# Reordering of the Vector and Scalar engine streams in the pipelined main loop: interleaved layernorm, equality and gate work, a different row split, and a shorter Vector tail

A Trainium2 kernel in raw Bass, reviewed for correctness before it was run.

## The reference

~~~python
import numpy as np
import jax
import jax.numpy as jnp
def _softmax(x, axis=-1):
    return jax.nn.softmax(x, axis=axis)
def _gelu(x):
    return jax.nn.gelu(x, approximate=True)
def _silu(x):
    return jax.nn.silu(x)
def _sigmoid(x):
    return jax.nn.sigmoid(x)
def _layernorm(x, axis=-1, eps=1e-05):
    m = jnp.mean(x, axis=axis, keepdims=True)
    v = jnp.var(x, axis=axis, keepdims=True)
    return (x - m) / jnp.sqrt(v + eps)
def _scatter_add(tgt, idx, src, axis=0):
    return tgt.at[idx].add(src)
def _segment_sum(src, seg, n):
    return jax.ops.segment_sum(src, seg, n)
kernel_name = 'mk_gnn_preln_d1_gnn_r64_351d08'
def setup_inputs(seed: int=0):
    np.random.seed(seed)
    _w = jnp.asarray
    def _rec_inputs():
        import jax
        import jax.numpy as jnp
        _gk = jax.random.key(seed)
        x = -0.0001006 + 1 * jax.random.normal(jax.random.fold_in(_gk, 1), (100000, 96), jnp.float32)
        src = jax.random.randint(jax.random.fold_in(_gk, 2), (25000,), 0, 100000, jnp.int32)
        dst = jax.random.randint(jax.random.fold_in(_gk, 3), (25000,), 0, 100000, jnp.int32)
        _o = jnp.argsort(dst, stable=True)
        src = src[_o]
        dst = dst[_o]
        edge_attr_64 = 0.000189758 + 1.00013 * jax.random.normal(jax.random.fold_in(_gk, 11), (25000, 64), jnp.float32)
        return (x, src, dst, edge_attr_64)
    x, src, dst, edge_attr_64 = _rec_inputs()
    def _L0_gnn_setup():
        import jax, jax.numpy as jnp
        import numpy as np
        N, E = (50000, 12500)
        NODE_DIM, EDGE_DIM = (96, 64)
        IN_DIM = 2 * NODE_DIM + EDGE_DIM
        key = jax.random.key(seed)
        k = jax.random.split(key, 7)
        h = jax.random.normal(k[0], (N, NODE_DIM), dtype=jnp.float32)
        edge_index = jax.random.randint(k[1], (2, E), 0, N, dtype=jnp.int64)
        edge_attr = jax.random.normal(k[2], (E, EDGE_DIM), dtype=jnp.float32)
        s = 1.0 / np.sqrt(IN_DIM)
        W_e = jax.random.uniform(k[3], (IN_DIM, NODE_DIM), jnp.float32, -s, s)
        b_e = jax.random.uniform(k[4], (NODE_DIM,), jnp.float32, -s, s)
        W_n = jax.random.uniform(k[5], (IN_DIM, NODE_DIM), jnp.float32, -s, s)
        b_n = jax.random.uniform(k[6], (NODE_DIM,), jnp.float32, -s, s)
        return {'h': h, 'edge_index': edge_index, 'edge_attr': edge_attr, 'W_e': W_e, 'b_e': b_e, 'W_n': W_n, 'b_n': b_n}
    _L0_gnn_all = _L0_gnn_setup()
    _L0_gnn_in = {k: v for k, v in _L0_gnn_all.items() if k in ('W_e', 'b_e', 'W_n', 'b_n')}
    del _L0_gnn_all
    return {'x': x, 'src': src, 'dst': dst, 'edge_attr_64': edge_attr_64, 'L0_gnn_W_e': _L0_gnn_in['W_e'], 'L0_gnn_b_e': _L0_gnn_in['b_e'], 'L0_gnn_W_n': _L0_gnn_in['W_n'], 'L0_gnn_b_n': _L0_gnn_in['b_n']}
def reference(x, src, dst, edge_attr_64, L0_gnn_W_e, L0_gnn_b_e, L0_gnn_W_n, L0_gnn_b_n):
    import jax
    import jax.numpy as jnp
    def _L0_gnn_ref(h, edge_index, edge_attr, W_e, b_e, W_n, b_n):
        import jax, jax.numpy as jnp
        import numpy as np
        N, E = (50000, 12500)
        NODE_DIM, EDGE_DIM = (96, 64)
        IN_DIM = 2 * NODE_DIM + EDGE_DIM
        src, dst = (edge_index[0], edge_index[1])
        concat = jnp.concatenate([h[src], h[dst], edge_attr], axis=-1)
        gates = jax.nn.sigmoid(concat @ W_e + b_e)
        messages = jax.nn.softplus(concat @ W_n + b_n)
        gated = gates * messages
        n = h.shape[0]
        h_new = jax.ops.segment_sum(gated, dst, num_segments=n)
        edge_count = jax.ops.segment_sum(jnp.ones((dst.shape[0],), h.dtype), dst, num_segments=n)
        edge_count = jnp.clip(edge_count, 1.0, None)[:, None]
        return h + h_new / edge_count
    edge_index = jnp.stack([src, dst])
    h = jnp.maximum(_layernorm(x, axis=-1), 0.0)
    x = x + _L0_gnn_ref(h, edge_index, edge_attr_64, L0_gnn_W_e, L0_gnn_b_e, L0_gnn_W_n, L0_gnn_b_n)
    return x
_drawn_inputs = setup_inputs
def setup_inputs(seed=0):
    import zlib
    import numpy as np
    out = dict(_drawn_inputs(seed))
    spreads = {}
    factors = {'L0_gnn_b_e': 28.764, 'L0_gnn_b_n': 21.866}
    for name, (base, spread) in spreads.items():
        noise = np.random.default_rng([zlib.crc32(name.encode()), seed]).standard_normal(out[name].shape)
        drawn = base * np.exp(spread * noise) if base else spread * noise
        out[name] = jnp.asarray(drawn.astype(out[name].dtype))
    for name, factor in factors.items():
        out[name] = (out[name] * factor).astype(out[name].dtype)
    return out
~~~

## The kernel before

This version passed the check below.

~~~python
import concourse.bass as bass
from concourse import mybir
from contextlib import ExitStack
FP32 = mybir.dt.float32
I32 = mybir.dt.int32
ALU = mybir.AluOpType
ACT = mybir.ActivationFunctionType
AX = mybir.AxisListType
P = 128
NODES, D = 100000, 96
EDGES, DE = 25000, 64
IN = 2 * D + DE
TILES = -(-EDGES // P)
TB = 4
STEPS = TILES // TB
LAST_EDGES = EDGES - (TILES - 1) * P
R = 16
CHUNK = P * R
ROWS = 2 * TB + R
NS = 4
OUTER = (STEPS - 1) // NS
BY_DVE = 3
PAD = float(1 << 20)
AHEAD = 2
EPS = 1e-5
SLACK = AHEAD * CHUNK - (TB - 1) * (CHUNK // TB)
assert STEPS * TB == TILES and OUTER * NS + 1 == STEPS and STEPS * CHUNK >= NODES > (STEPS - 1) * CHUNK
def build(nc, x, src, dst, edge_attr, w_e, b_e, w_n, b_n, out, count_table):
    ctx = ExitStack()
    with ctx:
        def sb(name, shape, dt=FP32):
            return ctx.enter_context(nc.sbuf_tensor(name, shape, dt))
        def pb(name, shape):
            return ctx.enter_context(nc.psum_tensor(name, shape, FP32))
        def sem(name):
            return ctx.enter_context(nc.semaphore(name))
        def sems(name):
            return [sem(f"{name}{u}") for u in range(NS)]
        ident = sb("ident", [P, P])
        ones = sb("ones", [P, P])
        later = sb("later", [P, P])
        weights = sb("weights", [P, 2, 2 * D])
        bias = sb("bias", [1, 2 * D])
        index_rows = sb("index_rows", [P, 3, 2, P], I32)
        index_rows_f = sb("index_rows_f", [P, 3, 2, P])
        limit_i = sb("limit_i", [P, 2], I32)
        limit = sb("limit", [P, 2])
        real = sb("real", [P, 2, P])
        broken = sb("broken", [P, 2, P])
        ahead = sb("ahead", [P, 2, P])
        runs = sb("runs", [P, 2])
        broken_sum = sb("broken_sum", [P, 1])
        runs_sum = sb("runs_sum", [P, 1])
        violations = sb("violations", [P, 1])
        skip = sb("skip", [P, 1])
        flag = sb("flag", [P, 1], I32)
        dst_col = sb("dst_col", [P, 1 + TILES])
        next_col = sb("next_col", [P, TILES])
        gather_f = sb("gather_f", [P, TILES + (NS - 1) * TB, 2])
        scatter_f = sb("scatter_f", [P, TILES])
        gather_idx = [sb(f"gather_idx{u}", [P, TB, 2], I32) for u in range(NS)]
        scatter_idx = [sb(f"scatter_idx{u}", [P, TB], I32) for u in range(NS)]
        node_x = [sb(f"node_x{u}", [P, R, D]) for u in range(NS)]
        node_out = [sb(f"node_out{u}", [P, R, D]) for u in range(NS)]
        edge_x = [sb(f"edge_x{u}", [P, TB, 2, D]) for u in range(NS)]
        concat = [sb(f"concat{u}", [P, TB, IN]) for u in range(NS)]
        dst_across = [sb(f"dst_across{u}", [P, TB, P], I32) for u in range(NS)]
        base = [sb(f"base{u}", [P, TB, D]) for u in range(2)]
        final = [sb(f"final{u}", [P, TB, D]) for u in range(NS)]
        rstd = [sb(f"rstd{u}", [P, ROWS]) for u in range(NS)]
        shift = [sb(f"shift{u}", [P, ROWS]) for u in range(NS)]
        stats = sb("stats", [P, ROWS, 6])
        half_diff = sb("half_diff", [P, ROWS])
        mean2 = [sb(f"mean2_{u}", [P, ROWS]) for u in range(NS)]
        sq_sum = sb("sq_sum", [P, ROWS])
        diff_sq = sb("diff_sq", [P, ROWS])
        var96 = sb("var96", [P, ROWS])
        log_var = sb("log_var", [P, ROWS])
        rough = sb("rough", [P, ROWS])
        rough_sq = sb("rough_sq", [P, ROWS])
        correction = sb("correction", [P, ROWS])
        concat_t = sb("concat_t", [P, 2, 2, 2, P])
        magnitude = sb("magnitude", [P, TB, 2 * D])
        log1p = sb("log1p", [P, TB, 2 * D])
        log_gate = sb("log_gate", [P, TB, D])
        gate = sb("gate", [P, TB, D])
        softplus = sb("softplus", [P, TB, D])
        same = sb("same", [P, 2, TB, P])
        count = sb("count", [P, TB])
        inv_count = sb("inv_count", [P, TB])
        messages = sb("messages", [P, TILES, D + 1])
        zeros = node_x[0][0:80, :, :].rearrange("p r d -> p (r d)")[:, 0:NODES // 80]
        diag = same[:, 0, 0, :]
        r_same = same[:, 0, 1, :]
        r_later = same[:, 0, 2, :]
        r_gather = sb("r_gather", [P, 1], I32)
        r_scatter = sb("r_scatter", [P, 1], I32)
        r_gather_f = sb("r_gather_f", [P, 1])
        r_mask = sb("r_mask", [P, 1])
        r_count = sb("r_count", [P, 1])
        r_count_new = sb("r_count_new", [P, 1])
        r_inv = sb("r_inv", [P, 1])
        r_row = sb("r_row", [P, D])
        r_row_new = sb("r_row_new", [P, D])
        trans_ps = [pb(f"trans_ps{h}", [P, 2, 2, P]) for h in range(2)]
        z_ps = [pb(f"z_ps{v}", [P, TB, 256]) for v in range(2)]
        sum_ps = pb("sum_ps", [P, TB, D + 1])
        side_ps = pb("side_ps", [P, 512])
        cols_ps = side_ps[:, 0:2 * P].rearrange("p (b e) -> p b e", b=2)
        r_ps = side_ps[:, 2 * P:4 * P]
        s_const = sem("s_const")
        s_load = sem("s_load")
        s_pad = sem("s_pad")
        s_prep = sem("s_prep")
        s_cols = sem("s_cols")
        s_cols_out = sem("s_cols_out")
        s_viol = sem("s_viol")
        s_viol_ps = sem("s_viol_ps")
        s_flag = sem("s_flag")
        s_ones = sem("s_ones")
        node_loaded = sems("node_loaded")
        edge_loaded = sems("edge_loaded")
        across_loaded = sems("across_loaded")
        gathered = sems("gathered")
        node_stored = sems("node_stored")
        scattered = sems("scattered")
        gather_idx_ready = sem("gather_idx_ready")
        stats_done = sem("stats_done")
        parts_done = sem("parts_done")
        diff_sq_done = sem("diff_sq_done")
        var_done = sem("var_done")
        log_var_done = sem("log_var_done")
        rough_done = sem("rough_done")
        newton1_done = sem("newton1_done")
        newton2_done = sem("newton2_done")
        rstd_done = sem("rstd_done")
        shift_done = sem("shift_done")
        edge_norm_done = sem("edge_norm_done")
        dve_norm_done = sem("dve_norm_done")
        node_norm_done = sem("node_norm_done")
        base_done = sem("base_done")
        node_sum_done = sem("node_sum_done")
        trans_done = [sem(f"trans_done{h}") for h in range(2)]
        trans_out = [sem(f"trans_out{h}") for h in range(2)]
        z_done = sem("z_done")
        magnitude_done = sem("magnitude_done")
        decay_done = sem("decay_done")
        log1p_done = sem("log1p_done")
        log_gate_done = sem("log_gate_done")
        softplus_done = sem("softplus_done")
        gate_done = sem("gate_done")
        message_done = sem("message_done")
        same_done = sem("same_done")
        sum_done = sem("sum_done")
        count_done = sem("count_done")
        inv_done = sem("inv_done")
        final_done = sem("final_done")
        pool_go = sem("pool_go")
        r_zeroed = sem("r_zeroed")
        r_written = sem("r_written")
        r_diag_done = sem("r_diag_done")
        r_across_done = sem("r_across_done")
        r_same_done = sem("r_same_done")
        r_later_done = sem("r_later_done")
        r_sum_done = sem("r_sum_done")
        r_mask_done = sem("r_mask_done")
        r_idx_done = sem("r_idx_done")
        r_gathered = sem("r_gathered")
        r_clamped = sem("r_clamped")
        r_inv_done = sem("r_inv_done")
        r_new_done = sem("r_new_done")
        block = ctx.enter_context(nc.Block())
        def steps(eng, step, tail, peeled=1):
            for i in range(NS * peeled):
                step(i, i // NS, i % NS)
            with eng.Fori(peeled, OUTER) as o:
                for u in range(NS):
                    step(o * NS + u, o, u)
            for i in range(STEPS - 1, STEPS + tail):
                step(i, i // NS, i % NS)
        def back(i, o, u, n):
            return i - n, o - (1 if n % NS > u else 0) - n // NS, (u - n) % NS
        def runs_step(i):
            return not isinstance(i, int) or 0 <= i < STEPS
        def wait(eng, semaphore, value):
            if not isinstance(value, int) or value > 0:
                eng.wait_ge(semaphore, value)
        def chunk_of(t, i):
            if isinstance(i, int):
                first = min(i * CHUNK, NODES - CHUNK)
                return t[first:first + CHUNK, :].rearrange("(p r) d -> p r d", p=P)
            v = t[0:(STEPS - 1) * CHUNK, :].rearrange("(c p r) d -> c p r d", p=P, r=R)
            return v[bass.ds(i, 1), :, :, :].rearrange("a p r d -> (a p) r d")
        WHOLE = (STEPS - 1) * TB * P
        @block.sync
        def _(sp):
            sp.wait_ge(s_pad, 1)
            half = P * P
            full = (TILES - 1) * P
            for n, (t, shift_by) in enumerate(((dst, 0), (dst, 1), (src, 0))):
                sp.dma_start(index_rows[:, n, 0, :], t[shift_by:shift_by + half].rearrange("(t e) -> t e", e=P)).then_inc(s_load, 16)
                sp.dma_start(index_rows[0:TILES - 1 - P, n, 1, :],
                             t[half + shift_by:full + shift_by].rearrange("(t e) -> t e", e=P)).then_inc(s_load, 16)
                k = LAST_EDGES - shift_by
                sp.dma_start(index_rows[TILES - 1 - P:TILES - P, n, 1, 0:k],
                             t[full + shift_by:EDGES].rearrange("(a e) -> a e", a=1)).then_inc(s_load, 16)
            def step(i, o, u):
                j, oj, uj = back(i, o, u, NS)
                if runs_step(j):
                    wait(sp, node_sum_done, j + 1)
                    if isinstance(j, int) and j == STEPS - 1:
                        sp.wait_ge(node_stored[(j - 1) % NS], 16 * ((j - 1) // NS + 1))
                    sp.dma_start(chunk_of(out, j), node_out[uj][:, :, :]).then_inc(node_stored[uj], 16)
                if runs_step(i):
                    sp.dma_start(node_x[u][:, :, :], chunk_of(x, i)).then_inc(node_loaded[u], 16)
                    wait(sp, trans_done[1], i - NS + 1)
                    wait(sp, same_done, i - NS + 1)
                    if isinstance(i, int) and i == STEPS - 1:
                        t0, m = WHOLE, (TB - 1) * P
                        sp.dma_start(concat[u][:, 0:TB - 1, 2 * D:IN],
                                     edge_attr[t0:t0 + m, :].rearrange("(t p) f -> p t f", p=P)).then_inc(edge_loaded[u], 16)
                        sp.dma_start(concat[u][0:LAST_EDGES, TB - 1, 2 * D:IN],
                                     edge_attr[t0 + m:EDGES, :]).then_inc(edge_loaded[u], 16)
                        a = dst_across[u][:, :, :].rearrange("p t e -> p (t e)")
                        sp.dma_start(a[:, 0:EDGES - t0], dst[t0:EDGES].partition_broadcast(P)).then_inc(across_loaded[u], 16)
                    else:
                        ev = edge_attr[0:WHOLE, :].rearrange("(b t p) f -> b p t f", t=TB, p=P)
                        dv = dst[0:WHOLE].rearrange("(b e) -> b e", e=TB * P)
                        if isinstance(i, int):
                            e_src, d_src = ev[i, :, :, :], dv[i, :]
                        else:
                            e_src = ev[bass.ds(i, 1), :, :, :].rearrange("a p t f -> (a p) t f")
                            d_src = dv[bass.ds(i, 1), :].rearrange("a e -> (a e)")
                        sp.dma_start(concat[u][:, :, 2 * D:IN], e_src).then_inc(edge_loaded[u], 16)
                        sp.dma_start(dst_across[u][:, :, :].rearrange("p t e -> p (t e)"),
                                     d_src.partition_broadcast(P)).then_inc(across_loaded[u], 16)
            steps(sp, step, NS)
            for u in range(NS):
                sp.wait_ge(node_stored[u], 16 * ((STEPS - 1 - u) // NS + 1))
        @block.gpsimd
        def _(pool):
            nc.gpsimd.memset(ident[:, :], 0.0).then_inc(s_const, 1)
            nc.gpsimd.memset(ones[:, :], 1.0).then_inc(s_const, 1)
            for b in range(2):
                nc.gpsimd.iota(limit_i[:, b:b + 1], pattern=[[0, 1]], base=(CHUNK // TB) * P * b + SLACK,
                               channel_multiplier=CHUNK // TB).then_inc(s_const, 1)
            pool.wait_ge(s_const, 4)
            nc.gpsimd.affine_select(out=ident[:, :], in_=ident[:, :], compare_op=ALU.not_equal, fill=1.0, base=0,
                                    pattern=[[-1, P]], channel_multiplier=1).then_inc(s_const, 1)
            nc.gpsimd.affine_select(out=later[:, :], in_=ones[:, :], compare_op=ALU.is_gt, fill=0.0, base=0,
                                    pattern=[[-1, P]], channel_multiplier=1).then_inc(s_const, 1)
            def step(i, o, u):
                if runs_step(i):
                    wait(pool, gather_idx_ready, i + 1)
                    wait(pool, base_done, i - NS + 1)
                    pool.sem_inc(pool_go, 1)
                    for t in range(TB):
                        for side in range(2):
                            nc.gpsimd.indirect_dma_start(
                                out=edge_x[u][:, t, side, :], out_offset=None, in_=x,
                                in_offset=bass.IndirectOffsetOnAxis(ap=gather_idx[u][:, t, side:side + 1], axis=0),
                            ).then_inc(gathered[u], 16)
                lag = NS + 2
                j, oj, uj = back(i, o, u, lag)
                if runs_step(j):
                    wait(pool, final_done, j + 1)
                    for n in range(AHEAD + 1 if isinstance(j, int) and j == 0 else 1):
                        c, oc, uc = back(i, o, u, lag - AHEAD + n)
                        if runs_step(c):
                            pool.wait_ge(node_stored[uc], oc * 16 + 16)
                    pool.sem_inc(pool_go, 1)
                    for t in range(TB):
                        nc.gpsimd.indirect_dma_start(
                            out=out, in_=final[uj][:, t, :], in_offset=None,
                            out_offset=bass.IndirectOffsetOnAxis(ap=scatter_idx[uj][:, t:t + 1], axis=0),
                            bounds_check=NODES - 1, oob_is_err=False).then_inc(scattered[uj], 16)
            steps(pool, step, NS + 2, peeled=2)
            for u in range(NS):
                pool.wait_ge(scattered[u], 16 * TB * ((STEPS - 1 - u) // NS + 1))
            pool.wait_ge(s_flag, 1)
            bad = pool.value_load(flag[0:1, 0:1], min_val=0, max_val=1)
            with pool.If(bad != 0):
                pool.wait_ge(r_zeroed, 1)
                pool.dma_start(count_table.rearrange("(p n) a -> p (n a)", p=80), zeros).then_inc(r_written, 16)
                with pool.Fori(0, TILES) as t:
                    pool.wait_ge(r_idx_done, t + 1)
                    pool.sem_inc(pool_go, 1)
                    nc.gpsimd.indirect_dma_start(out=r_count[:, :], out_offset=None, in_=count_table,
                                                 in_offset=bass.IndirectOffsetOnAxis(ap=r_gather[:, :], axis=0)
                                                 ).then_inc(r_gathered, 16)
                    pool.wait_ge(r_new_done, t + 1)
                    pool.sem_inc(pool_go, 1)
                    nc.gpsimd.indirect_dma_start(out=count_table, in_=r_count_new[:, :], in_offset=None,
                                                 out_offset=bass.IndirectOffsetOnAxis(ap=r_scatter[:, :], axis=0),
                                                 bounds_check=NODES - 1, oob_is_err=False).then_inc(r_written, 16)
                    pool.wait_ge(r_written, t * 16 + 32)
                with pool.Fori(0, TILES) as t:
                    pool.wait_ge(r_idx_done, t + TILES + 1)
                    pool.sem_inc(pool_go, 1)
                    nc.gpsimd.indirect_dma_start(out=r_count[:, :], out_offset=None, in_=count_table,
                                                 in_offset=bass.IndirectOffsetOnAxis(ap=r_gather[:, :], axis=0)
                                                 ).then_inc(r_gathered, 16)
                    nc.gpsimd.indirect_dma_start(out=r_row[:, :], out_offset=None, in_=out,
                                                 in_offset=bass.IndirectOffsetOnAxis(ap=r_gather[:, :], axis=0)
                                                 ).then_inc(r_gathered, 16)
                    pool.wait_ge(r_new_done, t + TILES + 1)
                    pool.sem_inc(pool_go, 1)
                    nc.gpsimd.indirect_dma_start(out=out, in_=r_row_new[:, :], in_offset=None,
                                                 out_offset=bass.IndirectOffsetOnAxis(ap=r_scatter[:, :], axis=0),
                                                 bounds_check=NODES - 1, oob_is_err=False).then_inc(r_written, 16)
                    pool.wait_ge(r_written, t * 16 + 16 * TILES + 32)
        @block.scalar
        def _(act):
            for n, w in enumerate((w_e, w_n)):
                act.dma_start(weights[:, :, n * D:(n + 1) * D], w.rearrange("(b p) d -> p b d", p=P)).then_inc(s_load, 16)
            for n, b in enumerate((b_e, b_n)):
                act.dma_start(bias[:, n * D:(n + 1) * D], b.rearrange("(a d) -> a d", a=1)).then_inc(s_load, 16)
            nc.scalar.preload_act_table_set("natural_log_exp_and_others")
            def norm_nodes(u, lo, hi):
                for r in range(lo, hi):
                    c = 2 * TB + r
                    last = nc.scalar.activation(node_out[u][:, r, :], node_x[u][:, r, :], ACT.Relu,
                                                bias=shift[u][:, c:c + 1], scale=rstd[u][:, c:c + 1])
                return last
            def step(i, o, u):
                k, ok, uk = back(i, o, u, 1)
                j, oj, uj = back(i, o, u, 2)
                if runs_step(k):
                    wait(act, shift_done, k + 1)
                    wait(act, trans_done[1], k - NS + 1)
                    wait(act, base_done, k - NS + 1)
                    for t in range(TB):
                        for side in range(2):
                            c = 2 * t + side
                            last = nc.scalar.activation(concat[uk][:, t, side * D:(side + 1) * D], edge_x[uk][:, t, side, :],
                                                        ACT.Relu, bias=shift[uk][:, c:c + 1], scale=rstd[uk][:, c:c + 1])
                    last.then_inc(edge_norm_done, 1)
                    wait(act, node_stored[uk], ok * 16)
                    norm_nodes(uk, 0, 4)
                if runs_step(k):
                    for h in range(2):
                        wait(act, trans_done[h], k + 1)
                        wait(act, z_done, k)
                        nc.scalar.activation(concat_t[:, h, :, :, :], trans_ps[h][:, :, :, :], ACT.Copy).then_inc(trans_out[h], 1)
                if runs_step(j):
                    wait(act, z_done, j + 1)
                    wait(act, log1p_done, j)
                    nc.scalar.activation(magnitude[:, :, :], z_ps[uj % 2][:, :, 0:2 * D], ACT.Abs).then_inc(magnitude_done, 1)
                    wait(act, magnitude_done, j + 1)
                    nc.scalar.activation(magnitude[:, :, :], magnitude[:, :, :], ACT.Exp, scale=-1.0).then_inc(decay_done, 1)
                    wait(act, decay_done, j + 1)
                    wait(act, softplus_done, j)
                    nc.scalar.activation(log1p[:, :, :], magnitude[:, :, :], ACT.Ln, bias=1.0).then_inc(log1p_done, 1)
                if runs_step(k):
                    norm_nodes(uk, 4, R - BY_DVE).then_inc(node_norm_done, 1)
                if runs_step(j):
                    wait(act, log_gate_done, j + 1)
                    wait(act, message_done, j)
                    nc.scalar.activation(gate[:, :, :], log_gate[:, :, :], ACT.Exp).then_inc(gate_done, 1)
                if runs_step(i):
                    wait(act, var_done, i + 1)
                    nc.scalar.activation(log_var[:, :], var96[:, :], ACT.Ln, scale=1.0 / D).then_inc(log_var_done, 1)
                    wait(act, log_var_done, i + 1)
                    nc.scalar.activation(rough[:, :], log_var[:, :], ACT.Exp, scale=-0.5).then_inc(rough_done, 1)
            steps(act, step, 2, peeled=2)
        @block.vector
        def _(dve):
            nc.vector.memset(index_rows[:, 0:2, :, :], int(PAD))
            nc.vector.memset(index_rows[:, 2, :, :], 0).then_inc(s_pad, 1)
            nc.vector.memset(dst_col[:, 0:1], -1.0).then_inc(s_pad, 1)
            nc.vector.memset(gather_f[:, TILES:, :], 0.0)
            nc.vector.memset(messages[:, :, D:D + 1], 1.0).then_inc(s_ones, 1)
            dve.wait_ge(s_load, 16 * 13)
            dve.wait_ge(s_const, 6)
            chain = [0]
            def link(ins):
                chain[0] += 1
                ins.then_inc(s_prep, 1)
                dve.wait_ge(s_prep, chain[0])
            nc.vector.tensor_copy(limit[:, :], limit_i[:, :])
            link(nc.vector.tensor_copy(index_rows_f[:, :, :, :], index_rows[:, :, :, :]))
            dst_r, next_r = index_rows_f[:, 0, :, :], index_rows_f[:, 1, :, :]
            nc.vector.tensor_tensor(broken[:, :, :], dst_r, next_r, ALU.is_gt)
            link(nc.vector.tensor_scalar(real[:, :, :], dst_r, PAD, None, ALU.is_lt))
            for b in range(2):
                last = nc.vector.scalar_tensor_tensor(out=ahead[:, b, :], in0=dst_r[:, b, :], scalar=limit[:, b:b + 1],
                                                      in1=real[:, b, :], op0=ALU.is_ge, op1=ALU.mult)
            link(nc.vector.tensor_tensor(runs[:, :], dst_r[:, :, 0], dst_r[:, :, P - 1], ALU.is_equal))
            link(nc.vector.tensor_tensor(broken[:, :, :], broken[:, :, :], ahead[:, :, :], ALU.add))
            link(nc.vector.tensor_tensor(runs[:, :], runs[:, :], real[:, :, 0], ALU.mult))
            nc.vector.tensor_reduce(broken_sum[:, :], broken[:, :, :], AX.XY, ALU.add)
            link(nc.vector.tensor_reduce(runs_sum[:, :], runs[:, :], AX.X, ALU.add))
            nc.vector.tensor_tensor(violations[:, :], broken_sum[:, :], runs_sum[:, :], ALU.add).then_inc(s_viol, 1)
            cols = cols_ps[:, :, :].rearrange("p b e -> p (b e)")
            dve.wait_ge(s_cols, 1)
            nc.vector.tensor_copy(dst_col[:, 1:1 + TILES], cols[:, 0:TILES]).then_inc(s_cols_out, 1)
            dve.wait_ge(s_cols_out, 1)
            nc.vector.tensor_scalar(gather_f[:, 0:TILES, 1], dst_col[:, 1:1 + TILES], float(NODES - 1), None, ALU.min)
            dve.wait_ge(s_cols, 2)
            nc.vector.tensor_tensor(next_col[:, :], dst_col[:, 1:1 + TILES], cols[:, 0:TILES], ALU.is_equal).then_inc(s_cols_out, 1)
            dve.wait_ge(s_cols, 3)
            nc.vector.tensor_copy(gather_f[:, 0:TILES, 0], cols[:, 0:TILES]).then_inc(s_cols_out, 1)
            dve.wait_ge(s_cols_out, 3)
            dve.wait_ge(s_viol_ps, 1)
            link(nc.vector.tensor_scalar(skip[:, :], r_ps[:, 0:1], 0.5, None, ALU.is_gt))
            nc.vector.tensor_copy(flag[:, :], skip[:, :]).then_inc(s_flag, 1)
            link(nc.vector.tensor_scalar(next_col[:, :], next_col[:, :], skip[:, 0:1], PAD, ALU.max, ALU.mult))
            link(nc.vector.tensor_tensor(scatter_f[:, :], next_col[:, :], dst_col[:, 1:1 + TILES], ALU.add))
            def gather_columns(i, u):
                cols4 = bass.ds(i * TB, TB) if not isinstance(i, int) else slice(i * TB, (i + 1) * TB)
                nc.vector.tensor_copy(gather_idx[u][:, :, :], gather_f[:, cols4, :]).then_inc(gather_idx_ready, 1)
            for u in range(NS):
                gather_columns(u, u)
            def tiles_of(i, first=0):
                if isinstance(i, int):
                    return slice(i * TB + first, i * TB + first + TB)
                return bass.ds(i * TB + first, TB)
            def step(i, o, u):
                k, ok, uk = back(i, o, u, 1)
                j, oj, uj = back(i, o, u, 2)
                if runs_step(k):
                    wait(dve, rough_done, k + 1)
                    nc.vector.tensor_tensor(rough_sq[:, :], rough[:, :], rough[:, :], ALU.mult).then_inc(newton1_done, 1)
                    wait(dve, newton1_done, k + 1)
                    nc.vector.scalar_tensor_tensor(out=correction[:, :], in0=rough_sq[:, :], scalar=-0.5 / D, in1=var96[:, :],
                                                   op0=ALU.mult, op1=ALU.mult).then_inc(newton2_done, 1)
                    wait(dve, newton2_done, k + 1)
                    wait(dve, node_norm_done, k - NS + 1)
                    nc.vector.scalar_tensor_tensor(out=rstd[uk][:, :], in0=correction[:, :], scalar=1.5, in1=rough[:, :],
                                                   op0=ALU.add, op1=ALU.mult).then_inc(rstd_done, 1)
                    wait(dve, rstd_done, k + 1)
                    nc.vector.scalar_tensor_tensor(out=shift[uk][:, :], in0=mean2[uk][:, :], scalar=-0.5, in1=rstd[uk][:, :],
                                                   op0=ALU.mult, op1=ALU.mult).then_inc(shift_done, 1)
                if runs_step(j):
                    wait(dve, final_done, j - 1)
                    wait(dve, edge_norm_done, j + 1)
                    nc.vector.tensor_tensor(base[uj % 2][:, :, :], edge_x[uj][:, :, 1, :], concat[uj][:, :, D:2 * D],
                                            ALU.add).then_inc(base_done, 1)
                    wait(dve, node_norm_done, j + 1)
                    wait(dve, dve_norm_done, j + 1)
                    nc.vector.scalar_tensor_tensor(out=node_out[uj][:, :, :], in0=node_out[uj][:, :, :], scalar=0.0,
                                                   in1=node_x[uj][:, :, :], op0=ALU.max, op1=ALU.add).then_inc(node_sum_done, 1)
                if runs_step(k):
                    wait(dve, shift_done, k + 1)
                    wait(dve, node_stored[uk], ok * 16)
                    for r in range(R - BY_DVE, R):
                        c = 2 * TB + r
                        last = nc.vector.tensor_scalar(node_out[uk][:, r, :], node_x[uk][:, r, :], rstd[uk][:, c:c + 1],
                                                       shift[uk][:, c:c + 1], ALU.mult, ALU.add)
                    last.then_inc(dve_norm_done, 1)
                if runs_step(i):
                    dve.wait_ge(gathered[u], o * (16 * 2 * TB) + 16 * 2 * TB)
                    n = i + NS
                    if not isinstance(n, int) or n < STEPS:
                        gather_columns(n, u)
                    for r in range(2 * TB):
                        nc.vector.bn_stats(stats[:, r, :], edge_x[u][:, r // 2, r % 2, :])
                    dve.wait_ge(node_loaded[u], o * 16 + 16)
                    for r in range(R):
                        last = nc.vector.bn_stats(stats[:, 2 * TB + r, :], node_x[u][:, r, :])
                    last.then_inc(stats_done, 1)
                    wait(dve, stats_done, i + 1)
                    nc.vector.tensor_tensor(half_diff[:, :], stats[:, :, 1], stats[:, :, 4], ALU.subtract).then_inc(parts_done, 1)
                    nc.vector.scalar_tensor_tensor(out=sq_sum[:, :], in0=stats[:, :, 2], scalar=D * EPS, in1=stats[:, :, 5],
                                                   op0=ALU.add, op1=ALU.add).then_inc(parts_done, 1)
                    nc.vector.tensor_tensor(mean2[u][:, :], stats[:, :, 1], stats[:, :, 4], ALU.add).then_inc(parts_done, 1)
                    wait(dve, parts_done, i * 3 + 3)
                    nc.vector.tensor_tensor(diff_sq[:, :], half_diff[:, :], half_diff[:, :], ALU.mult).then_inc(diff_sq_done, 1)
                    wait(dve, diff_sq_done, i + 1)
                    nc.vector.scalar_tensor_tensor(out=var96[:, :], in0=diff_sq[:, :], scalar=D / 4.0, in1=sq_sum[:, :],
                                                   op0=ALU.mult, op1=ALU.add).then_inc(var_done, 1)
                if runs_step(j):
                    wait(dve, log1p_done, j + 1)
                    wait(dve, gate_done, j)
                    wait(dve, message_done, j)
                    nc.vector.scalar_tensor_tensor(out=log_gate[:, :, :], in0=z_ps[uj % 2][:, :, 0:D], scalar=0.0,
                                                   in1=log1p[:, :, 0:D], op0=ALU.min, op1=ALU.subtract
                                                   ).then_inc(log_gate_done, 1)
                    nc.vector.scalar_tensor_tensor(out=softplus[:, :, :], in0=z_ps[uj % 2][:, :, D:2 * D], scalar=0.0,
                                                   in1=log1p[:, :, D:2 * D], op0=ALU.max, op1=ALU.add
                                                   ).then_inc(softplus_done, 1)
                m, om, um = back(i, o, u, 3)
                if runs_step(m):
                    wait(dve, sum_done, m + 1)
                    nc.vector.tensor_scalar(count[:, :], sum_ps[:, :, D], 1.0, None, ALU.max).then_inc(count_done, 1)
                    wait(dve, count_done, m + 1)
                    nc.vector.reciprocal(inv_count[:, :], count[:, :]).then_inc(inv_done, 1)
                    wait(dve, scattered[um], om * (16 * TB))
                    nc.vector.tensor_copy(scatter_idx[um][:, :], scatter_f[:, tiles_of(m)])
                    wait(dve, inv_done, m + 1)
                    for t in range(TB):
                        last = nc.vector.scalar_tensor_tensor(out=final[um][:, t, :], in0=sum_ps[:, t, 0:D],
                                                              scalar=inv_count[:, t:t + 1], in1=base[um % 2][:, t, :],
                                                              op0=ALU.mult, op1=ALU.add)
                    last.then_inc(final_done, 1)
                if runs_step(j):
                    wait(dve, across_loaded[uj], oj * 16 + 16)
                    for prev in range(2):
                        col = dst_col[:, tiles_of(j, 1 - prev)].unsqueeze(2).to_broadcast([P, TB, P])
                        last = nc.vector.tensor_tensor(same[:, prev, :, :], dst_across[uj][:, :, :], col, ALU.is_equal)
                    last.then_inc(same_done, 1)
                    wait(dve, gate_done, j + 1)
                    wait(dve, softplus_done, j + 1)
                    nc.vector.tensor_tensor(messages[:, tiles_of(j), 0:D], gate[:, :, :], softplus[:, :, :],
                                            ALU.mult).then_inc(message_done, 1)
            steps(dve, step, 3, peeled=2)
            bad = dve.value_load(flag[0:1, 0:1], min_val=0, max_val=1)
            def tile_indices(t, n):
                dst_t = dst_col[:, bass.ds(t + 1, 1)]
                dve.wait_ge(r_written, n * 16 + 16)
                nc.vector.tensor_scalar(diag, ident[:, :], dst_t, None, ALU.mult).then_inc(r_diag_done, 1)
                dve.wait_ge(r_across_done, n + 1)
                nc.vector.tensor_scalar(r_same, r_ps[:, P:2 * P], dst_t, None, ALU.is_equal).then_inc(r_same_done, 1)
                dve.wait_ge(r_same_done, n + 1)
                nc.vector.tensor_tensor(r_later, r_same, later[:, :], ALU.mult).then_inc(r_later_done, 1)
                dve.wait_ge(r_sum_done, n + 1)
                nc.vector.tensor_scalar(r_mask[:, :], r_ps[:, D + 1:D + 2], 0.5, PAD, ALU.is_gt, ALU.mult).then_inc(r_mask_done, 1)
                nc.vector.tensor_scalar(r_gather_f[:, :], dst_t, float(NODES - 1), None, ALU.min).then_inc(r_mask_done, 1)
                dve.wait_ge(r_mask_done, n * 2 + 2)
                nc.vector.tensor_copy(r_gather[:, :], r_gather_f[:, :])
                nc.vector.tensor_tensor(r_scatter[:, :], r_mask[:, :], dst_t, ALU.add).then_inc(r_idx_done, 1)
            with dve.If(bad != 0):
                nc.vector.memset(zeros, 0.0).then_inc(r_zeroed, 1)
                with dve.Fori(0, TILES) as t:
                    tile_indices(t, t)
                    dve.wait_ge(r_gathered, t * 16 + 16)
                    nc.vector.tensor_tensor(r_count_new[:, :], r_count[:, :], r_ps[:, D:D + 1], ALU.add).then_inc(r_new_done, 1)
                with dve.Fori(0, TILES) as t:
                    tile_indices(t, t + TILES)
                    dve.wait_ge(r_gathered, t * 32 + 16 * TILES + 32)
                    nc.vector.tensor_scalar(r_count_new[:, :], r_count[:, :], 1.0, None, ALU.max).then_inc(r_clamped, 1)
                    dve.wait_ge(r_clamped, t + 1)
                    nc.vector.reciprocal(r_inv[:, :], r_count_new[:, :]).then_inc(r_inv_done, 1)
                    dve.wait_ge(r_inv_done, t + 1)
                    nc.vector.scalar_tensor_tensor(out=r_row_new[:, :], in0=r_ps[:, 0:D], scalar=r_inv[:, 0:1], in1=r_row[:, :],
                                                   op0=ALU.mult, op1=ALU.add).then_inc(r_new_done, 1)
        @block.tensor
        def _(pe):
            pe.wait_ge(s_const, 6)
            pe.wait_ge(s_prep, 1)
            for n, row in enumerate((0, 1, 2)):
                if n:
                    pe.wait_ge(s_cols_out, n)
                nc.tensor.transpose(cols_ps[:, 0, :], index_rows_f[:, row, 0, :], ident[:, :])
                k = TILES - P
                nc.tensor.transpose(cols_ps[:, 1, 0:k], index_rows_f[0:k, row, 1, :], ident[0:k, 0:k]).then_inc(s_cols, 1)
            pe.wait_ge(s_viol, 1)
            pe.wait_ge(s_cols_out, 3)
            nc.tensor.matmul(r_ps[:, 0:1], ones[:, :], violations[:, :], start=True, stop=True).then_inc(s_viol_ps, 1)
            pe.wait_ge(s_ones, 1)
            pe.wait_ge(s_load, 16 * 13)
            def step(i, o, u):
                k, ok, uk = back(i, o, u, 1)
                if runs_step(k):
                    wait(pe, edge_norm_done, k + 1)
                    pe.wait_ge(edge_loaded[uk], ok * 16 + (32 if isinstance(k, int) and k == STEPS - 1 else 16))
                    for h in range(2):
                        wait(pe, trans_out[h], k)
                        for t in range(2):
                            for b in range(2):
                                last = nc.tensor.transpose(trans_ps[h][:, t, b, :], concat[uk][:, 2 * h + t, b * P:(b + 1) * P],
                                                           ident[:, :])
                        last.then_inc(trans_done[h], 1)
                    wait(pe, softplus_done, k - 1)
                    for h in range(2):
                        wait(pe, trans_out[h], k + 1)
                        for t in range(2):
                            z = z_ps[uk % 2][:, 2 * h + t, 0:2 * D]
                            nc.tensor.matmul(z, ones[0:1, :], bias[0:1, :], start=True, stop=False)
                            for b in range(2):
                                last = nc.tensor.matmul(z, concat_t[:, h, t, b, :], weights[:, b, :], start=False, stop=(b == 1))
                    last.then_inc(z_done, 1)
                j, oj, uj = back(i, o, u, 2)
                if runs_step(j):
                    wait(pe, message_done, j + 1)
                    wait(pe, same_done, j + 1)
                    wait(pe, final_done, j)
                    for t in range(TB):
                        if isinstance(j, int):
                            cur, prev = messages[:, j * TB + t, :], messages[:, max(j * TB + t - 1, 0), :]
                        else:
                            cur = messages[:, bass.ds(j * TB + t, 1), :].rearrange("p a c -> p (a c)")
                            prev = messages[:, bass.ds(j * TB + (t - 1), 1), :].rearrange("p a c -> p (a c)")
                        nc.tensor.matmul(sum_ps[:, t, :], same[:, 0, t, :], cur, start=True, stop=False)
                        last = nc.tensor.matmul(sum_ps[:, t, :], same[:, 1, t, :], prev, start=False, stop=True)
                    last.then_inc(sum_done, 1)
            steps(pe, step, 2, peeled=2)
            pe.wait_ge(s_flag, 1)
            bad = pe.value_load(flag[0:1, 0:1], min_val=0, max_val=1)
            def tile_sums(t, n):
                pe.wait_ge(r_diag_done, n + 1)
                nc.tensor.matmul(r_ps[:, P:2 * P], ones[:, :], diag, start=True, stop=True).then_inc(r_across_done, 1)
                pe.wait_ge(r_later_done, n + 1)
                m = messages[:, bass.ds(t, 1), :].rearrange("p a c -> p (a c)")
                nc.tensor.matmul(r_ps[:, 0:D + 1], r_same, m, start=True, stop=True)
                nc.tensor.matmul(r_ps[:, D + 1:D + 2], r_later, ones[:, 0:1], start=True, stop=True).then_inc(r_sum_done, 1)
            with pe.If(bad != 0):
                with pe.Fori(0, TILES) as t:
                    tile_sums(t, t)
                with pe.Fori(0, TILES) as t:
                    tile_sums(t, t + TILES)
_INS = ["x", "src", "dst", "edge_attr_64", "L0_gnn_W_e", "L0_gnn_b_e", "L0_gnn_W_n", "L0_gnn_b_n"]
def kernel(**inputs):
    import numpy as _np
    import concourse.bacc as _bacc
    from concourse import mybir as _mybir
    from concourse.bass_utils import run_bass_kernel_spmd as _run
    nc = _bacc.Bacc("TRN2", target_bir_lowering=False, num_devices=1)
    arrays, args = {}, []
    for name in _INS:
        a = _np.ascontiguousarray(inputs[name])
        arrays[f"in_{name}"] = a
        args.append(nc.dram_tensor(f"in_{name}", a.shape, _mybir.dt.from_np(a.dtype), kind="ExternalInput").ap())
    out = nc.dram_tensor("out", (NODES, D), FP32, kind="ExternalOutput").ap()
    count_table = nc.dram_tensor("count_table", (NODES, 1), FP32, kind="Internal").ap()
    build(nc, *args, out, count_table)
    return _run(nc, [arrays], core_ids=[0]).results[0]["out"]
~~~

## The change

The change fills the waits between dependent short instructions on the Vector and Scalar engines with independent work. Node statistics go between the Newton steps, the equality masks and `log_gate` go between the variance steps, and single node rows go between the Abs, Exp and Ln activations. One more node row per chunk moves from the Vector engine to the Scalar engine (`BY_DVE = 2`). The final-row computation becomes a helper, `rows_to_write`, which the last two steps call without an extra lag step, so the Vector tail shrinks from 3 to 2.

~~~diff
--- before.py
+++ after.py
@@ -18,9 +18,9 @@
 CHUNK = P * R
 ROWS = 2 * TB + R
 NS = 4
 OUTER = (STEPS - 1) // NS
-BY_DVE = 3
+BY_DVE = 2
 PAD = float(1 << 20)
 AHEAD = 2
 EPS = 1e-5
 SLACK = AHEAD * CHUNK - (TB - 1) * (CHUNK // TB)
@@ -335,9 +335,9 @@
                             last = nc.scalar.activation(concat[uk][:, t, side * D:(side + 1) * D], edge_x[uk][:, t, side, :],
                                                         ACT.Relu, bias=shift[uk][:, c:c + 1], scale=rstd[uk][:, c:c + 1])
                     last.then_inc(edge_norm_done, 1)
                     wait(act, node_stored[uk], ok * 16)
-                    norm_nodes(uk, 0, 4)
+                    norm_nodes(uk, 0, 2)
                 if runs_step(k):
                     for h in range(2):
                         wait(act, trans_done[h], k + 1)
                         wait(act, z_done, k)
@@ -345,22 +345,31 @@
                 if runs_step(j):
                     wait(act, z_done, j + 1)
                     wait(act, log1p_done, j)
                     nc.scalar.activation(magnitude[:, :, :], z_ps[uj % 2][:, :, 0:2 * D], ACT.Abs).then_inc(magnitude_done, 1)
+                if runs_step(k):
+                    norm_nodes(uk, 2, 3)
+                if runs_step(j):
                     wait(act, magnitude_done, j + 1)
                     nc.scalar.activation(magnitude[:, :, :], magnitude[:, :, :], ACT.Exp, scale=-1.0).then_inc(decay_done, 1)
+                if runs_step(k):
+                    norm_nodes(uk, 3, 4)
+                if runs_step(j):
                     wait(act, decay_done, j + 1)
                     wait(act, softplus_done, j)
                     nc.scalar.activation(log1p[:, :, :], magnitude[:, :, :], ACT.Ln, bias=1.0).then_inc(log1p_done, 1)
                 if runs_step(k):
-                    norm_nodes(uk, 4, R - BY_DVE).then_inc(node_norm_done, 1)
+                    norm_nodes(uk, 4, R - BY_DVE - 1)
                 if runs_step(j):
                     wait(act, log_gate_done, j + 1)
                     wait(act, message_done, j)
                     nc.scalar.activation(gate[:, :, :], log_gate[:, :, :], ACT.Exp).then_inc(gate_done, 1)
                 if runs_step(i):
                     wait(act, var_done, i + 1)
                     nc.scalar.activation(log_var[:, :], var96[:, :], ACT.Ln, scale=1.0 / D).then_inc(log_var_done, 1)
+                if runs_step(k):
+                    norm_nodes(uk, R - BY_DVE - 1, R - BY_DVE).then_inc(node_norm_done, 1)
+                if runs_step(i):
                     wait(act, log_var_done, i + 1)
                     nc.scalar.activation(rough[:, :], log_var[:, :], ACT.Exp, scale=-0.5).then_inc(rough_done, 1)
             steps(act, step, 2, peeled=2)
         @block.vector
@@ -414,24 +423,56 @@
             def tiles_of(i, first=0):
                 if isinstance(i, int):
                     return slice(i * TB + first, i * TB + first + TB)
                 return bass.ds(i * TB + first, TB)
+            def node_stats(u, lo, hi):
+                for r in range(lo, hi):
+                    last = nc.vector.bn_stats(stats[:, 2 * TB + r, :], node_x[u][:, r, :])
+                return last
+            def rows_to_write(m, om, um):
+                wait(dve, sum_done, m + 1)
+                nc.vector.tensor_scalar(count[:, :], sum_ps[:, :, D], 1.0, None, ALU.max).then_inc(count_done, 1)
+                wait(dve, scattered[um], om * (16 * TB))
+                nc.vector.tensor_copy(scatter_idx[um][:, :], scatter_f[:, tiles_of(m)])
+                wait(dve, count_done, m + 1)
+                nc.vector.reciprocal(inv_count[:, :], count[:, :]).then_inc(inv_done, 1)
+                wait(dve, inv_done, m + 1)
+                for t in range(TB):
+                    last = nc.vector.scalar_tensor_tensor(out=final[um][:, t, :], in0=sum_ps[:, t, 0:D],
+                                                          scalar=inv_count[:, t:t + 1], in1=base[um % 2][:, t, :],
+                                                          op0=ALU.mult, op1=ALU.add)
+                last.then_inc(final_done, 1)
+            def equality(j, uj, prev):
+                col = dst_col[:, tiles_of(j, 1 - prev)].unsqueeze(2).to_broadcast([P, TB, P])
+                return nc.vector.tensor_tensor(same[:, prev, :, :], dst_across[uj][:, :, :], col, ALU.is_equal)
             def step(i, o, u):
                 k, ok, uk = back(i, o, u, 1)
                 j, oj, uj = back(i, o, u, 2)
+                m, om, um = back(i, o, u, 3)
+                now = runs_step(i)
+                if now:
+                    dve.wait_ge(node_loaded[u], o * 16 + 16)
                 if runs_step(k):
                     wait(dve, rough_done, k + 1)
                     nc.vector.tensor_tensor(rough_sq[:, :], rough[:, :], rough[:, :], ALU.mult).then_inc(newton1_done, 1)
+                    if now:
+                        node_stats(u, 0, 1)
                     wait(dve, newton1_done, k + 1)
                     nc.vector.scalar_tensor_tensor(out=correction[:, :], in0=rough_sq[:, :], scalar=-0.5 / D, in1=var96[:, :],
                                                    op0=ALU.mult, op1=ALU.mult).then_inc(newton2_done, 1)
+                    if now:
+                        node_stats(u, 1, 2)
                     wait(dve, newton2_done, k + 1)
                     wait(dve, node_norm_done, k - NS + 1)
                     nc.vector.scalar_tensor_tensor(out=rstd[uk][:, :], in0=correction[:, :], scalar=1.5, in1=rough[:, :],
                                                    op0=ALU.add, op1=ALU.mult).then_inc(rstd_done, 1)
+                    if now:
+                        node_stats(u, 2, 3)
                     wait(dve, rstd_done, k + 1)
                     nc.vector.scalar_tensor_tensor(out=shift[uk][:, :], in0=mean2[uk][:, :], scalar=-0.5, in1=rstd[uk][:, :],
                                                    op0=ALU.mult, op1=ALU.mult).then_inc(shift_done, 1)
+                elif now:
+                    node_stats(u, 0, 3)
                 if runs_step(j):
                     wait(dve, final_done, j - 1)
                     wait(dve, edge_norm_done, j + 1)
                     nc.vector.tensor_tensor(base[uj % 2][:, :, :], edge_x[uj][:, :, 1, :], concat[uj][:, :, D:2 * D],
@@ -447,64 +488,57 @@
                         c = 2 * TB + r
                         last = nc.vector.tensor_scalar(node_out[uk][:, r, :], node_x[uk][:, r, :], rstd[uk][:, c:c + 1],
                                                        shift[uk][:, c:c + 1], ALU.mult, ALU.add)
                     last.then_inc(dve_norm_done, 1)
-                if runs_step(i):
+                if now:
+                    node_stats(u, 3, R)
                     dve.wait_ge(gathered[u], o * (16 * 2 * TB) + 16 * 2 * TB)
+                    for r in range(2 * TB):
+                        last = nc.vector.bn_stats(stats[:, r, :], edge_x[u][:, r // 2, r % 2, :])
+                    last.then_inc(stats_done, 1)
                     n = i + NS
                     if not isinstance(n, int) or n < STEPS:
                         gather_columns(n, u)
-                    for r in range(2 * TB):
-                        nc.vector.bn_stats(stats[:, r, :], edge_x[u][:, r // 2, r % 2, :])
-                    dve.wait_ge(node_loaded[u], o * 16 + 16)
-                    for r in range(R):
-                        last = nc.vector.bn_stats(stats[:, 2 * TB + r, :], node_x[u][:, r, :])
-                    last.then_inc(stats_done, 1)
+                if runs_step(j):
+                    wait(dve, across_loaded[uj], oj * 16 + 16)
+                    wait(dve, sum_done, j)
+                    equality(j, uj, 0)
+                if now:
                     wait(dve, stats_done, i + 1)
                     nc.vector.tensor_tensor(half_diff[:, :], stats[:, :, 1], stats[:, :, 4], ALU.subtract).then_inc(parts_done, 1)
                     nc.vector.scalar_tensor_tensor(out=sq_sum[:, :], in0=stats[:, :, 2], scalar=D * EPS, in1=stats[:, :, 5],
                                                    op0=ALU.add, op1=ALU.add).then_inc(parts_done, 1)
                     nc.vector.tensor_tensor(mean2[u][:, :], stats[:, :, 1], stats[:, :, 4], ALU.add).then_inc(parts_done, 1)
+                if runs_step(j):
+                    equality(j, uj, 1).then_inc(same_done, 1)
+                if now:
                     wait(dve, parts_done, i * 3 + 3)
                     nc.vector.tensor_tensor(diff_sq[:, :], half_diff[:, :], half_diff[:, :], ALU.mult).then_inc(diff_sq_done, 1)
+                if runs_step(j):
+                    wait(dve, log1p_done, j + 1)
+                    wait(dve, gate_done, j)
+                    nc.vector.scalar_tensor_tensor(out=log_gate[:, :, :], in0=z_ps[uj % 2][:, :, 0:D], scalar=0.0,
+                                                   in1=log1p[:, :, 0:D], op0=ALU.min, op1=ALU.subtract
+                                                   ).then_inc(log_gate_done, 1)
+                if now:
                     wait(dve, diff_sq_done, i + 1)
                     nc.vector.scalar_tensor_tensor(out=var96[:, :], in0=diff_sq[:, :], scalar=D / 4.0, in1=sq_sum[:, :],
                                                    op0=ALU.mult, op1=ALU.add).then_inc(var_done, 1)
                 if runs_step(j):
-                    wait(dve, log1p_done, j + 1)
-                    wait(dve, gate_done, j)
                     wait(dve, message_done, j)
-                    nc.vector.scalar_tensor_tensor(out=log_gate[:, :, :], in0=z_ps[uj % 2][:, :, 0:D], scalar=0.0,
-                                                   in1=log1p[:, :, 0:D], op0=ALU.min, op1=ALU.subtract
-                                                   ).then_inc(log_gate_done, 1)
                     nc.vector.scalar_tensor_tensor(out=softplus[:, :, :], in0=z_ps[uj % 2][:, :, D:2 * D], scalar=0.0,
                                                    in1=log1p[:, :, D:2 * D], op0=ALU.max, op1=ALU.add
                                                    ).then_inc(softplus_done, 1)
-                m, om, um = back(i, o, u, 3)
-                if runs_step(m):
-                    wait(dve, sum_done, m + 1)
-                    nc.vector.tensor_scalar(count[:, :], sum_ps[:, :, D], 1.0, None, ALU.max).then_inc(count_done, 1)
-                    wait(dve, count_done, m + 1)
-                    nc.vector.reciprocal(inv_count[:, :], count[:, :]).then_inc(inv_done, 1)
-                    wait(dve, scattered[um], om * (16 * TB))
-                    nc.vector.tensor_copy(scatter_idx[um][:, :], scatter_f[:, tiles_of(m)])
-                    wait(dve, inv_done, m + 1)
-                    for t in range(TB):
-                        last = nc.vector.scalar_tensor_tensor(out=final[um][:, t, :], in0=sum_ps[:, t, 0:D],
-                                                              scalar=inv_count[:, t:t + 1], in1=base[um % 2][:, t, :],
-                                                              op0=ALU.mult, op1=ALU.add)
-                    last.then_inc(final_done, 1)
-                if runs_step(j):
-                    wait(dve, across_loaded[uj], oj * 16 + 16)
-                    for prev in range(2):
-                        col = dst_col[:, tiles_of(j, 1 - prev)].unsqueeze(2).to_broadcast([P, TB, P])
-                        last = nc.vector.tensor_tensor(same[:, prev, :, :], dst_across[uj][:, :, :], col, ALU.is_equal)
-                    last.then_inc(same_done, 1)
+                if runs_step(m) and (now or i == STEPS):
+                    rows_to_write(m, om, um)
+                if runs_step(j):
                     wait(dve, gate_done, j + 1)
                     wait(dve, softplus_done, j + 1)
                     nc.vector.tensor_tensor(messages[:, tiles_of(j), 0:D], gate[:, :, :], softplus[:, :, :],
                                             ALU.mult).then_inc(message_done, 1)
-            steps(dve, step, 3, peeled=2)
+                if runs_step(j) and isinstance(i, int) and i >= STEPS:
+                    rows_to_write(j, oj, uj)
+            steps(dve, step, 2, peeled=2)
             bad = dve.value_load(flag[0:1, 0:1], min_val=0, max_val=1)
             def tile_indices(t, n):
                 dst_t = dst_col[:, bass.ds(t + 1, 1)]
                 dve.wait_ge(r_written, n * 16 + 16)
~~~

## The check

The check is the build for the chip, then a run in the instruction-level simulator with its race detector on. The run must end, and the outputs must be finite and agree with the reference within bounds. The ways it can end:

A. it passes
B. a data race: two accesses to the same memory (SBUF, PSUM or DRAM) that nothing orders, a PSUM bank conflict among them
C. a semaphore race: a wait that different increments can meet, or an increment or clear that is not ordered with a wait and can change what the wait sees
D. deadlock or hang: instructions wait on each other for ever, whether the build finds the cycle, the simulator stops, or the run times out
E. NaN or inf turns up in an output or on the way
F. wrong values: finite, but they differ from the reference by more than the check allows
G. a read of memory that was never written or still holds another tile's data, or an access out of bounds
H. the build refuses the kernel: no space, an operand or instruction that the hardware rules do not allow, or a check of the builder such as low-precision accumulation
I. the chip stops the program with an error

## The review, before the run

The loop has 49 steps: 0..7 peeled, 8..47 in the Fori, then 48, 49 and 50 for a tail of 2. In step i, k=i-1, j=i-2 and m=i-3.

**Tail of the Vector engine (least trusted).**
- `if runs_step(m) and (now or i == STEPS)` covers m=0..45 for i≤48 and m=46 at i=49. The closing `rows_to_write(j, oj, uj)` covers 47 at i=49 and 48 at i=50. At i=50, m=47 is skipped. That is 49 `final_done` increments, in order.
- At i=49, `rows_to_write(47)` waits `sum_done` 48. PE's sum 47 needs `message_done` 48, `same_done` 48 and `final_done` 47, all issued earlier in that step. PE's transposes for k=48 come first and need ACT step 49, which needs `shift_done` 49 from earlier in DVE step 49. There is no cycle.
- `inv_count` is rewritten for 47 right after final 46 read it. PE waited for `final_done` 47 before giving `sum_done` 48, so this is ordered.
- Base 47 is written and read in one step. The `softplus_done` wait and the `message_done`→`sum_done` chain lie between.
- Base 48 reuses slot 0 after `final_done` 47, which covers final 46.
- `scattered[3]` ≥ 11·64 needs scatter 43, which needs chunk 45 stored. `scattered[0]` ≥ 12·64 needs scatter 44, which needs chunk 46. Both come from earlier Vector steps.

**`stats`.** Rows 8..10 are now written at the start of step i. Their last readers were `half_diff`, `sq_sum` and `mean2` of step i-1, and that step waited `parts_done` afterwards. `stats_done` moved to the last edge `bn_stats`, which follows every node row in program order. At i=0 the `elif now` branch supplies rows 0..2.

**`node_x`.** The early wait `node_loaded[u], o * 16 + 16` needs SP step i, which needs `node_sum_done` i-3 from Vector step i-2. There is no cycle. The reload waits for `node_sum_done`, which follows `node_norm_done`, so the late ACT row is safe.

**`same` and `dst_across`.** `equality(j, uj, 0)` now runs before `rows_to_write`, and the new `wait(dve, sum_done, j)` protects the PE reads of step j-1. `same_done` sits on the second, later equality, so it covers both halves and the `dst_across` reload.

**`log_gate`, `softplus`, `log1p`, `z_ps`.**
- `log_gate` keeps `gate_done` j and `log1p_done` j+1. It no longer waits for `message_done`, but the message does not read it.
- `softplus` keeps `message_done` j.
- ACT's Ln waits `softplus_done` j, which follows `log_gate` in order.
- PE rewrites `z_ps[uk % 2]` after `softplus_done` k-1, so both readers of step k-2 are finished. ACT and Vector reads of one bank are separated by `log1p_done`.

**Norm rows.** ACT covers 0-2, 2-3, 3-4, 4-13 and 13-14; Vector covers 14 and 15. All 16 rows are written once. `node_norm_done` is on row 13, the last. It now follows `var_done` i+1, but its consumer in Vector step i+1 already waits for `rough_done` i+1, which comes later. At i=49 the block still runs for k=48.

**ACT/Vector cycle.** ACT Ln j → DVE `log_gate` j → ACT gate; DVE `var96` i → ACT `log_var` → `rough`; ACT gate → DVE message. Each arrow points forward in both streams.

**`var96`, `rough`, `log_var`, `sq_sum`.** Vector takes `rough_done` k+1 before touching them again, and `newton2_done` and `rstd_done` close its own reads before `var_done`.

**Gather and scatter indices.** `gather_columns` stays behind the `gathered[u]` wait. `scatter_idx` and `final` stay behind `scattered[um]`, and `final_done` follows both. The largest gather column is 207, inside the 208 = 196+12 of `gather_f`.

**Semaphores.** Next-trip increments of `node_loaded`, `across_loaded` and `gathered` still require work that follows the wait. Capacity and PSUM layout (8 banks) are unchanged.

**Numerics.** The formulas are the same; only row 13 changes engine.

Chances: A 89%, B 4%, C 1%, D 3%, E 0.5%, F 1%, G 0.5%, H 0.7%, I 0.3%.
Forecast: A

## The result

The version passed the check.

## Which parts matter

Each of these was run through the same check:

- the change without its part at lines 451 to 469 (from `if runs_step(i):`) of the kernel before: failed with a data race ("RaceCondition: Single-core race (core 0) / WRITE(stats) without proper synchronization with prior op WRITE(stats) which is DVE instruction #30, but this WRITE is only synchronized with DVE instructions through #26. / Prior Instruction I-1547 : DVE BNStats wait:S[node_loaded0]>=16 out=[dt.float32@stats_set+48:[[144, 128], [1, 6]]] in=[dt.float32@node_x0_set:[[1536, 128], [1, 96]]] ")
- the change without its part at lines 473 to 506 (from `wait(dve, log1p_done, j + 1)`) of the kernel before: failed with a data race ("RaceCondition: Single-core race (core 0) / WRITE(log_gate) without proper synchronization with prior op WRITE(log_gate) which is DVE instruction #135, but this WRITE is only synchronized with DVE instructions through #134. / Prior Instruction I-1680 : DVE TensorScalarPtr wait:S[log1p_done]>=1 out=[dt.float32@log_gate_set:[[384, 128], [1, 384]]] in=[dt.float32@z_ps0_set:[[1024, 128], [256, 4], [1, 96]], 0, dt.float32@log1p_set:[[768, 128], [192, 4], [1, 96]]] op0=AluOpType.min reverse0=False op1=AluOpType.subtract reverse1=False apply_transpose=False is_t")

## Why

The version holds because every moved access has a semaphore between it and the older access to the same bytes. The two runs with a part left out show that program order on the Vector engine does not satisfy the race detector.

**`stats`.** The new code writes each row once per step: rows 8 to 10 early, rows 11 to 23 in `node_stats(u, 3, R)`, and rows 0 to 7 last. The last edge `bn_stats` carries `last.then_inc(stats_done, 1)`. `wait(dve, stats_done, i + 1)` then closes the writes and `wait(dve, parts_done, i * 3 + 3)` closes the readers, both before the next step's early rows.

With the old block kept, row 8 was written twice in one step. The report names offset +48, which is 8 · 6, and the wait `S[node_loaded0]>=16`. Counting Vector instructions from the prelude, the four `gather_columns` are #26 to #29 and the first early row in step 0 is #30. The `gathered[0]` wait proves only `gather_idx_ready` 1, which is #26, and that matches "only synchronized with DVE instructions through #26".

**`log_gate`.** Each write after the first waits `wait(dve, gate_done, j)`. The Scalar engine's read of the previous `log_gate` waited `log_gate_done`, so this one wait orders both the old write and the old read. Dropping `message_done` in front of it is harmless, because the message reads `gate` and `softplus`. The wait now stands before `softplus`, which overwrites what the previous message read.

With the old lines kept, `log_gate` was written again after `var96`. The wait `S[log1p_done]>=1` puts the prior write at j=0, so i=2. `diff_sq` stands directly before that write, and `wait(dve, diff_sq_done, i + 1)` proves the Vector stream only as far as `diff_sq`. This fits "through #134" against a prior write at #135.

**`same`.** Before the change, the equality stood after the rows for m = j-1, whose `wait(dve, sum_done, m + 1)` is `sum_done` j. The first equality now precedes them, so `wait(dve, sum_done, j)` is stated in its own right. It covers the PE reads of j-1 and, through PE's `same_done` wait, both halves of the old write. Moving the equality without that wait would let Vector overwrite masks that PE is still reading (not run).

**Node rows.** The Scalar engine writes rows 0 to 13 in five pieces and the Vector engine rows 14 and 15. `node_norm_done` sits on row 13, the last. That row has its own `if runs_step(k):`, so it still runs at i=49. Leaving the increment on an earlier piece would release the node sum too soon (not run).

**Tail.** `if runs_step(m) and (now or i == STEPS):` gives the rows of steps 0 to 46, and the closing `rows_to_write(j, oj, uj)` gives 47 at i=49 and 48 at i=50. That makes 49 `final_done` increments, each step once and in order. With `runs_step(m)` alone as the condition, step 47's rows would be written a second time at i=50; without `or i == STEPS`, step 46's rows would not be written at all (neither was run). The closing call stands after the message multiply, which PE needs before it can raise `sum_done`. Placed before it, Vector would wait for a sum that depends on its own later instruction (not run).

**Not settled.** The two runs each leave out a whole block and fail because old and new code write the same bytes twice. They do not isolate the `sum_done` wait, the tail condition or the place of `node_norm_done`. For those, the passing run and the reading of the code are the evidence.

## On a chip

The pass says nothing about whether the interleaving saves time on a chip, and no chip run or timing is shown. The Trainium skill's VectorE page says the drain between Vector instructions does not make a same-engine read-after-write safe, so on a chip the kernel rests on the semaphore waits quoted here, as the code has them.

## The review in hindsight

The forecast was right. The deciding steps were three: `stats` ("that step waited `parts_done` afterwards"), `same` ("the new `wait(dve, sum_done, j)` protects the PE reads of step j-1"), and the tail, where 49 `final_done` increments were counted out and the `sum_done` 48 wait was traced through PE.

One gap is real though small. For `stats` the review named the last readers, and for `log_gate` it said only which waits were kept and that the message does not read it. It did not say what orders one write after the previous write on the same engine. Both left-out runs fail on exactly that kind of pair. The lines that close it were in the code: `wait(dve, stats_done, i + 1)` for `stats`, and `wait(dve, gate_done, j)` for `log_gate` by way of the Scalar engine's `log_gate_done` wait.

## What to carry to other kernels

When instructions move within one engine's stream, check write after write on that same engine as well as reads: both left-out runs failed on a second write to the same buffer that no semaphore ordered. For each wait, work out which instruction number it proves; a wait on the result of the instruction just before a write does not cover that write. When work is moved to a new place, make sure the old place no longer does it.
